# A change to a kernel

A Trainium2 kernel in raw Bass. Each change is traced through the code before it is run; then its result is given, and at the end why.

## The inputs

From the reference program:

~~~python
kernel_name = 'mk_decoder_preln_d2_seqx_r4_122df2'
~~~

The reference program's inputs, by name, type and shape:

~~~text
x: float32 [4, 512, 512]
fside_BxS2xS2_0: float32 [4, 512, 512]
ctx_1024: float32 [4, 512, 256]
fside_BxSx2_0: float32 [4, 512, 2]
L0_attn_conv_w: float32 [512, 1, 4]
L0_attn_conv_b: float32 [512]
L0_attn_xproj_w: float32 [160, 512]
L0_attn_dtproj_w: float32 [512, 128]
L0_attn_dtproj_b: float32 [512]
L0_attn_A_log: float32 [512, 16]
L0_attn_D_skip: float32 [512]
L0_ffn_W_router: float32 [512, 8]
L0_ffn_We_gate: float32 [8, 512, 352]
L0_ffn_We_up: float32 [8, 512, 352]
L0_ffn_We_down: float32 [8, 352, 512]
L0_ffn_Ws_gate: float32 [512, 704]
L0_ffn_Ws_up: float32 [512, 704]
L0_ffn_Ws_down: float32 [704, 512]
L1_attn_Wq: float32 [512, 2048]
L1_attn_Wk: float32 [512, 2048]
L1_attn_Wv: float32 [512, 2048]
L1_attn_conv_q_w: float32 [2048, 4]
L1_attn_conv_q_b: float32 [2048]
L1_attn_conv_k_w: float32 [2048, 4]
L1_attn_conv_k_b: float32 [2048]
L1_attn_conv_v_w: float32 [2048, 4]
L1_attn_conv_v_b: float32 [2048]
L1_attn_Wfa: float32 [512, 128]
L1_attn_Wfb: float32 [128, 2048]
L1_attn_A_log: float32 [16]
L1_attn_dt_bias: float32 [2048]
L1_attn_Wb: float32 [512, 16]
L1_attn_Wga: float32 [512, 128]
L1_attn_Wgb: float32 [128, 2048]
L1_attn_o_norm_w: float32 [128]
L1_attn_Wo: float32 [2048, 512]
L1_xattn_Wq: float32 [512, 512]
L1_xattn_Wkv: float32 [256, 1024]
L1_xattn_Wout: float32 [512, 512]
L1_xattn_bout: float32 [512]
L1_ffn_w1: float32 [1408, 512]
L1_ffn_w2: float32 [1408, 512]
L1_ffn_w3: float32 [512, 1408]
~~~

## The kernel

This version passes the check below. Parts that the changes do not touch are left out, as marked.

~~~python
from contextlib import ExitStack
import concourse.bass as bass
from concourse import mybir
F32 = mybir.dt.float32
BF16 = mybir.dt.bfloat16
U32 = mybir.dt.uint32
U16 = mybir.dt.uint16
I32 = mybir.dt.int32
ALU = mybir.AluOpType
ACT = mybir.ActivationFunctionType
AX = mybir.AxisListType.X
P = 128
B, S, D = 4, 512, 512
T = B * S
NT = T // P
DT = D // P
TPB = S // P
# ... lines 18 to 23 left out
    def sb(self, name, shape, dt=F32):
        return self.enter_context(self.nc.sbuf_tensor(f"{self.phase}_{name}", shape, dt))
    def ps(self, name, shape, dt=F32):
        return self.enter_context(self.nc.psum_tensor(f"{self.phase}_{name}", shape, dt))
    def sem(self, name):
        return self.nc.alloc_semaphore(f"{self.phase}_{name}")
# ... lines 30 to 59 left out
        turned = [sc.ps(f"turned{j}", [P, DT, P]) for j in range(2)]
# ... lines 61 to 130 left out
STATE, RANK, TAPS = 16, 128, 4
def selective_scan_layer(nc, g):
    UNITS = DT * STATE
    RING = 4
# ... lines 135 to 150 left out
        hT = sc.sb("hT", [P, DT, S])
# ... lines 152 to 362 left out
                    last = dve.tensor_scalar(d_diag[:, k, :], g["ident"][:], d_skip[:, k:k + 1], None, ALU.mult)
# ... lines 364 to 506 left out
def smooth_quant_layer(nc, g):
    KT = (DT, INNER // P)
    JOBS = [(b, lin) for lin in range(2) for b in range(B)]
    N = len(JOBS)
    PARTS_OF_JOB = 4
    HALF_ROWS = 2
    with Scope(nc, "sq_h") as outer:
        hT = outer.sb("hT", [P, DT, T])
        layer_norm(nc, g, "sq", hT)
        with Scope(nc, "sq") as sc:
# ... lines 517 to 574 left out
            with nc.Block() as block:
# ... lines 576 to 593 left out
                                last = pool.tensor_scalar(spread[:, i % 2, r, :], g["ones"][:], along[:, r:r + 1], None, ALU.mult)
# ... lines 595 to 728 left out
                def _(pe):
                    def scales(slot, i):
                        pass
                    def turn_rows(i, q):
# ... lines 733 to 735 left out
                        for r in range(HALF_ROWS):
                            at = slice((HALF_ROWS * h + r) * P, (HALF_ROWS * h + r + 1) * P)
# ... lines 738 to 776 left out
EXPERTS, TOP_K, HIDDEN = 8, 2, 352
HIDDEN_TILES = [(m, min(P, HIDDEN - m)) for m in range(0, HIDDEN, P)]
HT = len(HIDDEN_TILES)
SLOT_TILES = TOP_K * T // P + EXPERTS - 1
ROWS_RING = 4
def expert_layer(nc, g):
    with Scope(nc, "moe") as sc:
# ... lines 784 to 793 left out
        hT = sc.sb("hT", [P, 2, DT, P])
# ... lines 795 to 807 left out
        before = sc.sb("before", [P, P])
# ... lines 809 to 832 left out
        turned_ps = sc.ps("turned", [P, DT, P])
# ... lines 834 to 882 left out
        with nc.Block() as block:
            @block.sync
            def _(sp):
# ... lines 886 to 891 left out
                def load_down(i):
                    to = w_d[:, i % 2, :, :]
# ... lines 894 to 896 left out
                    src = g["w_down"][bass.ds(e, 1), :, :].rearrange("o h d -> (o h) d")
# ... lines 898 to 910 left out
                for j in range(NT, J):
# ... lines 912 to 923 left out
                    src = slot_rows[i] if kind == "slot" else h_rows[i]
# ... lines 925 to 1000 left out
            def _(dve):
# ... lines 1002 to 1040 left out
                def place_tokens():
# ... lines 1042 to 1054 left out
                    dve.tensor_tensor_scan(tiles_end[:], g["ones"][:, 0:EXPERTS], tiles[:], 0.0, ALU.mult, ALU.add)
                    dve.tensor_tensor_scan(number[:], g["ones"][:, 0:SLOT_TILES], g["ones"][:, 0:SLOT_TILES], -1.0, ALU.mult, ALU.add)
                    dve.drain()
                    shape = [P, SLOT_TILES, EXPERTS]
# ... lines 1059 to 1143 left out
            def _(pe):
# ... lines 1145 to 1153 left out
                def gates_ups(j, half, e):
                    kind = jobs[j][0]
                    to = (gate_ps, up_ps)[half][j % 2]
                    lo = half * HIDDEN
# ... lines 1158 to 1221 left out
HEADS, K = 16, 128
L2_EPS, O_EPS = 1e-6, 1e-5
CHUNK = P
CHUNKS = S // CHUNK
HALVES = [1, 2, 4, 8, 16, 32, 64]
SMALL = 16
BLOCKS = CHUNK // SMALL
# ... lines 1229 to 1234 left out
def delta_inputs(nc, g, neg_a, root_beta):
    PAD = 32
    RING = 4
    GROUPS = [(0, TPB), (TPB, NT)]
    with Scope(nc, "kda_in") as sc:
        hT = sc.sb("hT", [P, DT, T])
# ... lines 1241 to 1249 left out
        turned = [sc.ps(f"turned{j}", [P, DT, P]) for j in range(2)]
# ... lines 1251 to 1272 left out
        with nc.Block() as block:
# ... lines 1274 to 1296 left out
            def _(dve):
                def statistics(i):
                    lo, hi = GROUPS[i]
# ... lines 1300 to 1306 left out
                def invert(i):
                    lo, hi = GROUPS[i]
# ... lines 1309 to 1339 left out
            def _(act):
                def root(i):
                    lo, hi = GROUPS[i]
# ... lines 1343 to 1402 left out
def delta_heads(nc, g, neg_a, root_beta):
    NL = len(HALVES)
    N = HEADS * B
    GROUP = 4
    KEPT = 2 * GROUP
    UNIT_BLOCKS = CHUNKS * BLOCKS
    HALF = CHUNK // 2
    FIRST, SECOND = slice(0, HALF), slice(HALF, CHUNK)
    with Scope(nc, "delta_rule") as sc:
# ... lines 1412 to 1416 left out
        hT = sc.sb("hT", [P, 2, DT, S])
# ... lines 1418 to 1451 left out
        products = sc.sb("products", [2 * UNIT_BLOCKS, SMALL // 2 * SMALL // 2 * SMALL // 2])
# ... lines 1453 to 1496 left out
        v_copied = sc.sem("v_copied")
# ... lines 1498 to 1590 left out
        def block_rows(tile, p, c):
            lo = p * UNIT_BLOCKS + c * BLOCKS
            return tile[lo:lo + BLOCKS, 0:SMALL, :]
        with nc.Block() as block:
# ... lines 1595 to 1669 left out
            def _(pool):
# ... lines 1671 to 1716 left out
                def block_part(tile, s, row, col):
                    rows = tile[:].rearrange("q i j -> q (i j)").rearrange("q (b y) -> q b y", y=2 * s * (SMALL + 1))
                    lo = row * s * SMALL + col * s
                    return rows[:, :, lo:lo + s * SMALL].rearrange("q b (i j) -> q b i j", j=SMALL)[:, :, :, 0:s]
                def multiply(to, left, right, s):
                    pairs = SMALL // (2 * s)
                    prod = products[:, 0:pairs * s * s * s].rearrange("q (b a c k) -> q b a c k", b=pairs, a=s, c=s)
                    shape = [2 * UNIT_BLOCKS, s, s, s]
# ... lines 1725 to 1728 left out
                    width = s
# ... lines 1730 to 1760 left out
            def _(act):
                act.wait_ge(params_loaded, 16 * 8)
                act.wait_ge(eps_made, 1)
                def front(slot, n):
# ... lines 1765 to 1775 left out
                    if slot in (0, 1):
                        act.wait_ge(proj_done, PROJ * n + Q + slot + 1)
                        reach(act, state_ops_done, n - 1)
                        act.activation(qk[p][:, slot, :], flat(proj_ps[1 - slot]), ACT.Identity, bias=conv_b[slot][:, h:h + 1],
                                       scale=conv_w[slot][:, h, TAPS - 1:TAPS]).then_inc(first_tap, 1)
                    if slot in SILU_SLOTS:
# ... lines 1782 to 1785 left out
                        if i == 0:
                            reach(act, o_norm_done, n - 3)
                            act.activation(q_square[:, n % 4, :], qk[p][:, 0, :], ACT.Square, scale=O_EPS ** 0.5 * K).then_inc(squared, 1)
# ... lines 1789 to 1794 left out
                    elif slot == 6:
                        act.wait_ge(norm_ln, n + 1)
                        act.activation(k_scale[:], k_scale[:], ACT.Exp, scale=-0.5).then_inc(k_scale_done, 1)
                        act.wait_ge(softplus_done, n + 1)
                        reach(act, state_ops_done, n)
                        act.activation(prefix[:], lnu[:], ACT.Exp, scale=neg_a[:, h:h + 1]).then_inc(decay_done, 1)
                    if slot == V_OUT_SLOT:
                        act.wait_ge(v_projected, n + 1)
                        reach(act, v_turned, n - 1)
                        act.activation(v[p][:], flat(level_ps[0]), ACT.Identity, bias=conv_b[2][:, h:h + 1],
                                       scale=conv_w[2][:, h, TAPS - 1:TAPS]).then_inc(first_tap_v, 1)
                def middle(slot, n):
                    b, h, p = where(n)
                    if slot == 0:
                        act.wait_ge(k_turned, n + 1)
                        reach(act, to_state, CHUNKS * (n - 2))
                        act.activation(k_rows[n % 3][:], proj_ps[1][:], ACT.Copy).then_inc(bank_read[1], 1)
# ... lines 1812 to 1814 left out
                    elif slot == V_SLOT:
                        reach(act, to_state, CHUNKS * (n - 2))
                        act.wait_ge(v_turned, n + 1)
                        for c in range(CHUNKS):
                            last = act.activation(v_rows[n % 3][:, c, :], level_ps[1][:, c, :], ACT.Copy,
                                                  scale=root_beta[:, b * TPB + c, h:h + 1])
                        last.then_inc(v_copied, 1)
                def late(slot, n):
                    p = n % 2
                    if slot == GATE_SLOT:
                        act.wait_ge(gate_done, n + 1)
                        reach(act, o_ready, n - 1)
                        act.activation(gate[p][:], flat(proj_ps[1]), ACT.Tanh, scale=0.5).then_inc(bank_read[1], 1)
                    for i, (at, name, left, right, by, _, _) in enumerate(steps):
                        if at == slot and by == COPY_A:
                            act.wait_ge(inv_done, NS * n + i + 1)
                            if name == TURN_FIRST:
                                act.activation(first_T, inv_ps[i % 2][FIRST, :, FIRST], ACT.Copy).then_inc(inv_copied, 1)
                            elif name == CORNER_T:
                                act.activation(corner_T, inv_ps[i % 2][SECOND, :, FIRST], ACT.Copy).then_inc(inv_copied, 1)
                            elif name == CORNER:
                                act.activation(X[p][FIRST, :, SECOND], inv_ps[i % 2][FIRST, :, FIRST], ACT.Copy, scale=-1.0).then_inc(inv_copied, 1)
                            else:
                                act.activation(inv[name][:], inv_ps[i % 2][:], ACT.Copy).then_inc(inv_copied, 1)
                def back(slot, n):
                    if slot in VD_COPY_SLOTS:
# ... lines 1841 to 1843 left out
                        act.activation(vd[:], seq_ps[:, 1, :], ACT.Copy).then_inc(vd_copied, 1)
# ... lines 1845 to 1848 left out
                    elif slot == LN_SLOT:
                        act.wait_ge(o_norm_done, n + 1)
                        act.activation(o_inv[:], flat(seq_ps), ACT.Ln, bias=eps[:, 1:2], scale=1.0 / K).then_inc(o_ln, 1)
                    if slot == EXP_SLOT:
                        act.wait_ge(o_ln, n + 1)
                        act.activation(o_inv[:], o_inv[:], ACT.Exp, scale=-0.5).then_inc(o_inv_done, 1)
                pipeline(front, middle, late, back)
            @block.vector
            def _(dve):
# ... lines 1858 to 1862 left out
                def front(slot, n):
# ... lines 1864 to 1888 left out
                    def second_halves(i):
                        s = HALVES[i]
                        shape = [P, 2, S // (2 * s), s]
                        dve.tensor_tensor(qk_second[:, i % 2, :, :].rearrange("p j (n s) -> p j n s", s=s),
                                          qk[p][:].rearrange("p j (n two s) -> p j n two s", two=2, s=s)[:, :, :, 1, :],
                                          halves(prefix[:], s, 1).unsqueeze(1).to_broadcast(shape), ALU.mult).then_inc(second_ready, 1)
# ... lines 1895 to 1968 left out
                def late(slot, n):
                    p = n % 2
                    for i, (at, name, left, right, by, _, _) in enumerate(steps):
                        if at == slot and by != COPY_A:
# ... lines 1973 to 1975 left out
                            else:
                                dve.tensor_tensor(X[p][:], X[p][:], inv_ps[i % 2][:],
                                                  ALU.add if by == ADD else ALU.subtract).then_inc(inv_added, 1)
                def back(slot, n):
                    p = n % 2
                    if slot in RHS_SLOTS[1:]:
                        c = RHS_SLOTS.index(slot)
                        dve.wait_ge(from_state, (CHUNKS - 1) * n + c)
                        dve.tensor_tensor(rhs[:], v_rows[n % 3][:, c, :], seq_ps[:, 0, :], ALU.subtract).then_inc(rhs_done, 1)
# ... lines 1985 to 2000 left out
                def project(slot, n):
                    if slot == ADD_SLOT and n >= GROUP:
                        m = n - GROUP
                        xr = g["x"][:, m // HEADS * TPB + m % GROUP, :]
                        dve.wait_ge(out_done, m + 1)
                        dve.tensor_tensor(xr, xr, out_ps, ALU.add).then_inc(out_added, 1)
# ... lines 2007 to 2013 left out
            def _(pe):
                pe.wait_ge(masks_made, 1)
                def front(slot, n):
# ... lines 2017 to 2023 left out
                    if slot in (0, 1, V_PROJ_SLOT):
# ... lines 2025 to 2031 left out
                        to = flat(level_ps[0] if i == 2 else proj_ps[1 - i])
# ... lines 2033 to 2035 left out
                    if slot == NORM_K_SLOT:
                        pe.wait_ge(bank_read[0], 3 * n + 2)
                        pe.wait_ge(squared, 2 * n + 2)
                        pe.matmul(flat(proj_ps[0]), g["ones"][:], k_square[:], start=True, stop=True).then_inc(proj_done, 1)
                    if slot == LEVEL_SLOT:
                        pe.wait_ge(k_normed, n + 1)
                        pe.wait_ge(conv_v_done, n + 1)
                        for c in range(CHUNKS):
                            at = slice(c * CHUNK, (c + 1) * CHUNK)
                            last = pe.matmul(level_ps[0][:, c, :], qk[p][:, 1, at], qk[p][:, 0, at], start=True, stop=True)
                        last.then_inc(level_done, 1)
                    if LEVEL_SLOT <= slot < LEVEL_SLOT + 2 * NL and (slot - LEVEL_SLOT) % 2 == 0:
# ... lines 2048 to 2053 left out
                        for c in range(CHUNKS):
                            at = slice(c * CHUNK, (c + 1) * CHUNK)
# ... lines 2056 to 2099 left out
                def back(slot, n):
                    p = n % 2
                    if slot < 3 * CHUNKS:
                        c, part = divmod(slot, 3)
                        at = slice(c * CHUNK, (c + 1) * CHUNK)
                        last_state = state[:, (c + 1) % 2, :]
                        if part == 0 and c > 0:
# ... lines 2107 to 2109 left out
                            pe.matmul(seq_ps[:, 0, :], qk_state[n % 3][:, 1, at], last_state, start=True, stop=True).then_inc(from_state, 1)
                        elif part == 1:
                            if c == 0:
                                pe.wait_ge(inv_copied, NC * (n + 1))
                                reach(pe, out_added, n - GROUP)
                                pe.wait_ge(v_copied, n + 1)
# ... lines 2116 to 2119 left out
                        elif part == 2:
# ... lines 2121 to 2124 left out
                            if c > 0:
                                pe.matmul(o_ps[:, at], last_state, qk_state[n % 3][:, 0, at], start=True, stop=False)
                            pe.matmul(o_ps[:, at], vd[:], QT[n % 3][:, c, :], start=(c == 0), stop=True).then_inc(to_state, 1)
                    elif slot == NORM_SLOT:
                        pe.wait_ge(o_summed, n + 1)
                        pe.wait_ge(state_done, (CHUNKS - 1) * (n + 1))
                        pe.matmul(flat(seq_ps), g["ones"][:], o_square[:], start=True, stop=True).then_inc(o_norm_done, 1)
                def project(slot, n):
                    if slot == OUT_SLOT and n >= GROUP:
                        m = n - GROUP
                        t, base = m % GROUP, m // GROUP * GROUP
                        pe.wait_ge(o_ready, base + GROUP)
                        if n < N:
                            pe.wait_ge(o_ln, n + 1)
                        reach(pe, out_added, m)
                        for i in range(GROUP):
                            pe.wait_ge(wo_loaded, 16 * (base + GROUP))
                            last = pe.matmul(out_ps, o_kept[:, (base + i) % KEPT, t * P:(t + 1) * P], w_o[:, i, :],
                                             start=(i == 0), stop=(i == GROUP - 1))
                        last.then_inc(out_done, 1)
                def tail(slot, n):
                    back(slot, n)
                    project(slot, n)
                pipeline(front, middle, late, tail)
                for n in range(N, N + GROUP):
                    project(OUT_SLOT, n)
X_HEADS, X_DIM, CTX_DIM = 32, 16, 256
# ... lines 2152 to 2158 stand in the diff
TWO_PI = 6.283185307179586
TURN = [6.28125, 0.0019350051879882812, 3.019916050561733e-07]
HALF_PI, PI_BELOW = 1.5707963267948966, 3.1415925
def cross_attention_layer(nc, g):
    with Scope(nc, "xattn") as outer:
        v_tiles = outer.sb("v_tiles", [P, B, DT, TPB, P])
        with Scope(nc, "xattn_q") as inner:
            hT = inner.sb("hT", [P, DT, T])
            layer_norm(nc, g, "xattn", hT)
            cos = inner.sb("cos", [P, NT, ANGLES])
            sin = inner.sb("sin", [P, NT, ANGLES])
            rotary_tables(nc, g, cos, sin)
            project_qkv(nc, g, hT, v_tiles, cos, sin)
        attended = outer.sb("attended", [P, B, DT, S])
        sums = outer.sb("sums", [P, B, DT, HEADS_PER_TILE, TPB])
        attend(nc, g, v_tiles, attended, sums)
        project_attended(nc, g, attended, sums)
def rotary_tables(nc, g, cos, sin):
    with Scope(nc, "tables") as sc:
# ... lines 2178 to 2183 left out
        with nc.Block() as block:
# ... lines 2185 to 2189 left out
            def _(dve):
                dve.wait_ge(pos_loaded, 16)
                for f, freq in enumerate(FREQUENCIES):
# ... lines 2193 to 2196 left out
                dve.tensor_scalar(turns[:], turns[:], ROUND, None, ALU.subtract)
                for part in TURN:
                    dve.drain()
                    dve.scalar_tensor_tensor(angle[:], turns[:], -part, angle[:], ALU.mult, ALU.add)
                dve.drain()
                dve.tensor_scalar(angle[:], angle[:], PI_BELOW, -PI_BELOW, ALU.min, ALU.max)
                dve.drain()
                dve.scalar_tensor_tensor(quarter[:], angle[:], -1.0, angle[:], ALU.mult, ALU.max)
                dve.drain()
                dve.tensor_scalar(quarter[:], quarter[:], -1.0, HALF_PI, ALU.mult, ALU.add).then_inc(reduced, 1)
            @block.scalar
            def _(act):
                act.wait_ge(reduced, 1)
# ... lines 2210 to 2221 stand in the diff
        parts = sc.sb("parts", [P, 2, 2, PARTS, DT, S], BF16)
        q_ps = [sc.ps(f"q_ps{j}", [P, D]) for j in range(2)]
        k_ps = [sc.ps(f"k_ps{j}", [P, D]) for j in range(2)]
        v_ps = [sc.ps(f"v_ps{j}", [P, DT, P]) for j in range(2)]
# ... lines 2226 to 2232 stand in the diff
        turned = sc.sem("turned")
        first_done = sc.sem("first_done")
# ... lines 2235 to 2241 stand in the diff
            def _(sp):
                sp.sem_inc(qkv_done, 2)
                sp.sem_inc(v_copied, 2)
# ... lines 2245 to 2364 stand in the diff
    RING = 4
    GROUP = 4
    WEIGH_AT = 1
    COLS = 2 * X_DIM
    def head(j):
        return 2 * (j % GROUP) + j // GROUP
    with Scope(nc, "attend") as sc:
        bout = sc.sb("bout", [P, D])
        q_stack = sc.sb("q_stack", [P, RING, S], BF16)
        k_stack = sc.sb("k_stack", [P, RING, S], BF16)
        v_head = sc.sb("v_head", [P, H, TPB, COLS])
# ... lines 2376 to 2378 left out
        probsT = sc.sb("probsT", [P, H, TPB, S])
        scores = [sc.ps(f"scores{i}", [P, S]) for i in range(TPB)]
        turned = [sc.ps(f"turned{j}", [P, TPB, P]) for j in range(2)]
        out_ps = sc.ps("out_ps", [P, S])
        bout_loaded = sc.sem("bout_loaded")
        stack_loaded = [sc.sem(f"stack_loaded{s}") for s in range(RING)]
# ... lines 2385 to 2394 left out
        v_flat = v_tiles[:].rearrange("p b c i d -> p (b c) i d")
        out_flat = attended[:].rearrange("p b c s -> p (b c) s")
        sums_flat = sums[:].rearrange("p b c h i -> p (b c) h i")
        q_dram = g["parts_dram"][0].rearrange("e b c p s -> e (b c) p s")
        k_dram = g["parts_dram"][1].rearrange("e b c p s -> e (b c) p s")
        def steps(engine, step):
            for j in range(H):
                step(0, j, j == 0, False, True)
            with engine.Fori(1, N - 1) as n:
                for j in range(H):
                    step(n, j, False, False, False)
            for j in range(H):
                step(N - 1, j, False, j == H - 1, False)
        with nc.Block() as block:
            @block.sync
            def _(sp):
                sp.sem_inc(scores_done, RING * TPB)
                sp.sem_inc(exp_done, TPB)
                sp.sem_inc(weighed, 2)
                sp.sem_inc(sums_copied, 2)
                sp.dma_start(bout[:], g["bout"].rearrange("(o n) -> o n", o=1).to_broadcast([P, D])).then_inc(bout_loaded, 16)
                with sp.Fori(0, N) as n:
                    for j in range(H):
# ... lines 2418 to 2429 stand in the diff
                pool.drain()
                with pool.Fori(0, N) as n:
                    for j in range(H):
                        at = slice(head(j) * X_DIM, (head(j) + 1) * X_DIM)
                        to = slice(j // GROUP * X_DIM, (j // GROUP + 1) * X_DIM)
                        pool.wait_ge(weighed, n * 2 + j // GROUP + 1)
                        pool.tensor_copy(v_head[:, j, :, to], v_flat[:, n, :, at]).then_inc(v_ready, 1)
                pool.wait_ge(bout_loaded, 16)
                for t in range(NT):
                    pool.tensor_tensor(g["x"][:, t, :], g["x"][:, t, :], bout[:], ALU.add)
            @block.tensor
# ... lines 2441 to 2447 stand in the diff
                                  start=True, stop=True).then_inc(scores_done, 1)
                def turn(n, j, i):
                    m = n * H + j
                    pe.wait_ge(exp_done, TPB + TPB * (m + 1))
                    pe.wait_ge((even_copied, odd_copied)[i % 2], 2 * m + i // 2)
                    for q in range(TPB):
                        last = pe.transpose(turned[i % 2][:, q, :], probs[:, j % 2, q, i * P:(i + 1) * P], g["ident"][:])
                    last.then_inc(probs_turned, 1)
                def weigh(n, half, i):
                    m = n * H + half * GROUP + GROUP - 1
                    pe.wait_ge((even_copied, odd_copied)[i % 2], 2 * m + i // 2 + 1)
                    if i == 0:
                        pe.wait_ge(v_ready, m + 1)
                        if half == 0:
                            pe.wait_ge(out_copied, n)
                    for q in range(GROUP):
                        j = half * GROUP + q
                        last = pe.matmul(out_ps[q * COLS:(q + 1) * COLS, :], v_head[:, j, i, :], probsT[:, j, i, :],
                                         start=(half == 0 and i == 0), stop=(half == 1 and i == TPB - 1))
                    if i == TPB - 1:
                        last.then_inc(weighed, 1)
                def step(n, j, first, last, first_tile):
                    if first:
                        score(n, j)
                    if not last:
                        score(*((n, j + 1) if j + 1 < H else (n + 1, 0)))
# ... lines 2474 to 2485 left out
            def _(dve):
                def maximum(n, j, i):
                    m = n * H + j
                    dve.wait_ge(scores_done, RING * TPB + TPB * m + i + 1)
# ... lines 2490 to 2493 left out
                def step(n, j, first, last, first_tile):
                    m = n * H + j
# ... lines 2496 to 2498 left out
                    for i in range(TPB):
                        if not last:
                            maximum(*((n, j + 1) if j + 1 < H else (n + 1, 0)), i)
                        if i % 2 == 1:
# ... lines 2503 to 2505 left out
                            dve.tensor_copy(probsT[:, j, i, :], turned[1][:].rearrange("p a b -> p (a b)")).then_inc(odd_copied, 1)
# ... lines 2507 to 2513 left out
            def _(act):
# ... lines 2515 to 2520 left out
                def step(n, j, first, last, first_tile):
# ... lines 2522 to 2525 left out
                    for i in range(TPB):
                        if i % 2 == 0:
# ... lines 2528 to 2530 left out
                            act.activation(probsT[:, j, i, :], turned[0][:].rearrange("p a b -> p (a b)"),
                                           ACT.Copy).then_inc(even_copied, 1)
# ... lines 2533 to 2607 left out
FFN = 1408
FT = FFN // P
# ... lines 2610 to 2612 left out
def bitlinear_layer(nc, g):
    with Scope(nc, "ffn") as outer:
        h = outer.sb("h", [P, NT, D])
        wq = [outer.sb("w1q", [P, DT, FFN], BF16), outer.sb("w2q", [P, DT, FFN], BF16), outer.sb("w3q", [P, FT, D], BF16)]
        w_mean = outer.sb("w_mean", [P, 3])
        with Scope(nc, "ternary") as sc:
# ... lines 2619 to 2623 left out
            part = sc.sb("part", [P, 3])
# ... lines 2625 to 2637 left out
            with nc.Block() as block:
# ... lines 2639 to 2650 left out
                def _(act):
# ... lines 2652 to 2654 left out
                    for i in range(3):
                        act.wait_ge(w_loaded[i], 16)
                        act.activation(flat_weights(i), w[:, i, :], ACT.Abs, accum_out=part[:, i:i + 1]).then_inc(part_done, 1)
                        if i > 0:
                            act.wait_ge(inv_ready, i)
                            act.activation(w[:, i - 1, :], w[:, i - 1, :], ACT.Identity, bias=round_up[:, 0:1],
                                           scale=inv[:, i - 1:i]).then_inc(rounded_up, 1)
                    act.wait_ge(inv_ready, 3)
                    act.wait_ge(part_done, 3)
                    act.activation(w[:, 2, :], w[:, 2, :], ACT.Identity, bias=round_up[:, 0:1], scale=inv[:, 2:3]).then_inc(rounded_up, 1)
                @block.tensor
                def _(pe):
                    for i in range(3):
                        pe.wait_ge(part_done, i + 1)
                        pe.matmul(total[i][:], g["ones"][:], part[:, i:i + 1], start=True, stop=True).then_inc(total_done, 1)
# ... lines 2670 to 2703 left out
        with Scope(nc, "ternary_ffn") as sc:
# ... lines 2705 to 2740 left out
            with nc.Block() as block:
# ... lines 2742 to 2750 left out
                def _(dve):
                    def quantize(t, p):
# ... lines 2753 to 2762 left out
                        dve.tensor_scalar(xq[:], rounded[:], ROUND, None, ALU.subtract).then_inc(xq_done, 1)
                    def activate(t, p):
# ... lines 2765 to 2780 left out
                        dve.tensor_scalar(aq[:], act_rounded[:], ROUND, None, ALU.subtract).then_inc(aq_done, 1)
# ... lines 2782 to 2798 left out
                def _(pe):
# ... lines 2800 to 2817 left out
                    def step(t, p, first, last_step):
# ... lines 2819 to 2821 left out
                        for c, (lo, n) in enumerate(FFN_CHUNKS):
# ... lines 2823 to 2825 left out
                            for i, to in ((0, gate_ps), (1, up_ps)):
                                for k in range(DT):
                                    last = pe.matmul(to[buffer(p, c)][:, 0:n], xqT[:, p, k, :], wq[i][:, k, lo:lo + n],
# ... lines 2829 to 2839 left out
                def _(act):
                    def copy_act(t):
                        act.wait_ge(aq_turned, t + 1)
                        act.wait_ge(out_done, t)
                        act.activation(aqT[:], aq_ps[:, 0:FT, :], ACT.Copy).then_inc(aq_copied, 1)
                    def copy(t, p):
                        act.wait_ge(xq_turned, t + 1)
                        act.activation(xqT[:, p, :, :], xq_ps[:], ACT.Copy).then_inc(xq_copied, 1)
                    def step(t, p, first, last):
                        if first:
                            copy(t, p)
                        for c, (lo, n) in enumerate(FFN_CHUNKS):
# ... lines 2852 to 2856 left out
                            act.activation(silu[:, j, 0:n], gate_ps[j][:, 0:n], ACT.Silu,
                                           scale=scales[:, p, 0:1]).then_inc(silu_done, 1)
# ... lines 2859 to 2865 left out
def program(nc, arrays, phases):
    g = {name.removeprefix("in_"): nc.dram_tensor(name, a.shape, mybir.dt.from_np(a.dtype), kind="ExternalInput").ap()
         for name, a in arrays.items()}
    out = nc.dram_tensor("out_0_dram", (B, S, D), F32, kind="ExternalOutput").ap()
    g["out_dram"] = out.rearrange("b s d -> (b s) d")
    g["h_dram"] = nc.dram_tensor("h_dram", (T, D), F32).ap()
    g["slots_dram"] = nc.dram_tensor("slots_dram", (SLOT_TILES * P, D), F32).ap()
    g["y_dram"] = nc.dram_tensor("y_dram", (SLOT_TILES * P, D), F32).ap()
    g["bc_dram"] = nc.dram_tensor("bc_dram", (2 * STATE, T), F32).ap()
    g["beta_dram"] = nc.dram_tensor("beta_dram", (HEADS, T), F32).ap()
    g["hT_dram"] = nc.dram_tensor("hT_dram", (B, P, DT, S), F32).ap()
# ... lines 2877 to 2883 stand in the diff
        g["ident16"] = sc.sb("ident16", [P, P], BF16)
        g["ones"] = sc.sb("ones", [P, P])
        g["x_loaded"] = [sc.sem(f"x_loaded{b}") for b in range(B)]
        load_constants(nc, g)
        for phase in phases:
            with nc.cleanup_on_exit():
                phase(nc, g)
def lay_out(inputs):
    import numpy as np
    def turned(name):
        return np.ascontiguousarray(np.swapaxes(np.asarray(inputs[name]), -1, -2))
    def plain(name, *shape):
        return np.ascontiguousarray(np.asarray(inputs[name]).reshape(shape or np.shape(inputs[name])))
# ... lines 2897 to 2900 left out
    return {
# ... lines 2902 to 2904 left out
        "in_xproj_wT": turned("L0_attn_xproj_w"),
        "in_dtproj_wT": turned("L0_attn_dtproj_w"),
# ... lines 2907 to 2909 left out
        "in_gate_up_T": turned("fside_BxS2xS2_0"),
        "in_down_T": turned("ctx_1024"),
# ... lines 2912 to 2951 left out
~~~

## The check

Each version is built for the chip and then run in the instruction-level simulator with its race detector on. The run must end, and the outputs must be finite and agree with the reference within bounds. A version can fail by a data race, a semaphore race, a deadlock, NaN or inf, wrong values, a read of memory that it has not written, or a refusal by the build. The simulator fills memory that was never written with NaN and refuses most reads of bytes that still belong to an earlier tile.

## Change 1, to the kernel above

~~~diff
--- before.py
+++ after.py
@@ -2152,7 +2152,7 @@
 AXES, HALF = 2, 4
 ANGLES = AXES * HALF
 PARTS = 3
-PART_PAIRS = [(a, b) for a in range(PARTS) for b in range(PARTS) if a + b < 2 * PARTS - 2]
+PAIRS = PARTS * PARTS - 1
 FREQUENCIES = [10000.0 ** (-i / HALF) for i in range(HALF)]
 HEADS_PER_TILE = P // X_DIM
 CT = CTX_DIM // P
@@ -2210,12 +2210,10 @@
                 act.activation(cos[:], quarter[:].rearrange("p t a f -> p t (a f)"), ACT.Sin)
                 act.activation(sin[:], angle[:].rearrange("p t a f -> p t (a f)"), ACT.Sin)
 def project_qkv(nc, g, hT, v_tiles, cos, sin):
-    BODY = 2 * TPB
     with Scope(nc, "qkv") as sc:
         wq = sc.sb("wq", [P, DT, D])
         wkv = sc.sb("wkv", [P, CT, 2 * D])
-        h_tile = sc.sb("h_tile", [P, 2, DT, P])
-        ctx_tile = sc.sb("ctx_tile", [P, 2, CT, P])
+        ctx = sc.sb("ctx", [P, 2, CT, S])
         products = sc.sb("products", [P, 2, 4, D // 2])
         rotated = sc.sb("rotated", [P, 2, D])
         rest = sc.sb("rest", [P, 2, DT, P])
@@ -2226,7 +2224,6 @@
         turned_ps = [sc.ps(f"turned{i}", [P, DT, P]) for i in range(2)]
         w_loaded = sc.sem("w_loaded")
         ctx_loaded = [sc.sem(f"ctx_loaded{j}") for j in range(2)]
-        h_copied = sc.sem("h_copied")
         qkv_done = sc.sem("qkv_done")
         v_copied = sc.sem("v_copied")
         rotated_done = sc.sem("rotated_done")
@@ -2235,7 +2232,7 @@
         rest_done = sc.sem("rest_done")
         second_done = sc.sem("second_done")
         parts_done = sc.sem("parts_done")
-        parts_stored = sc.sem("parts_stored")
+        parts_stored = [sc.sem(f"parts_stored{j}") for j in range(2)]
         SCALES = (float(X_DIM) ** -0.5, 1.0)
         with nc.Block() as block:
             @block.sync
@@ -2245,120 +2242,111 @@
                 sp.sem_inc(rotated_done, 4)
                 sp.dma_start(wq[:], g["wq"].rearrange("(k p) n -> p k n", p=P)).then_inc(w_loaded, 16)
                 sp.dma_start(wkv[:], g["wkv"].rearrange("(k p) n -> p k n", p=P)).then_inc(w_loaded, 16)
-                with sp.Fori(0, B // 2) as bb:
-                    for half in range(2):
-                        for i in range(TPB):
-                            sp.wait_ge(qkv_done, bb * BODY + half * TPB + i + 1)
-                            sp.dma_start(ctx_tile[:, i % 2, :, :], g["ctx_T"][2 * bb + half].rearrange("(k p) t -> p k t", p=P)[
-                                :, :, i * P:(i + 1) * P]).then_inc(ctx_loaded[i % 2], 16)
+                for b in range(B):
+                    if b >= 2:
+                        sp.wait_ge(qkv_done, 2 + TPB * (b - 1))
+                    sp.dma_start(ctx[:, b % 2, :, :], g["ctx_T"][b].rearrange("(k p) t -> p k t", p=P)).then_inc(ctx_loaded[b % 2], 16)
                 sp.wait_ge(w_loaded, 32)
                 for j in range(2):
-                    sp.wait_ge(ctx_loaded[j], 16 * NT // 2)
+                    sp.wait_ge(ctx_loaded[j], 16 * B // 2)
             @block.gpsimd
             def _(pool):
-                with pool.Fori(0, B // 2) as bb:
-                    for half in range(2):
-                        for i in range(TPB):
-                            for w in range(2):
-                                n = 2 * (bb * BODY + half * TPB + i) + w
-                                at = slice(i * P, (i + 1) * P)
-                                pool.wait_ge(rest_done, n + 1)
-                                pool.tensor_tensor(parts[:, half, w, 1, :, at], rest[:, w, :, :],
-                                                   g["ones"][:].unsqueeze(1).to_broadcast([P, DT, P]), ALU.mult).then_inc(second_done, 1)
-                                pool.wait_ge(second_done, n + 1)
-                                pool.tensor_tensor(parts[:, half, w, 2, :, at], rest[:, w, :, :], parts[:, half, w, 1, :, at],
-                                                   ALU.subtract).then_inc(parts_done, 1)
-                        pool.wait_ge(parts_done, 2 * (bb * BODY + (half + 1) * TPB))
+                for t in range(NT):
+                    b, i = divmod(t, TPB)
+                    at = slice(i * P, (i + 1) * P)
+                    for w in range(2):
+                        n = 2 * t + w
+                        pool.wait_ge(rest_done, n + 1)
+                        pool.tensor_tensor(parts[:, b % 2, w, 1, :, at], rest[:, w, :, :],
+                                           g["ones"][:].unsqueeze(1).to_broadcast([P, DT, P]), ALU.mult).then_inc(second_done, 1)
+                        pool.wait_ge(second_done, n + 1)
+                        pool.tensor_tensor(parts[:, b % 2, w, 2, :, at], rest[:, w, :, :], parts[:, b % 2, w, 1, :, at],
+                                           ALU.subtract).then_inc(parts_done, 1)
+                    if i == TPB - 1:
+                        pool.wait_ge(parts_done, 2 * (t + 1))
                         for w in range(2):
-                            for at, pair in enumerate(PART_PAIRS):
-                                pool.dma_start(g["parts_dram"][w, at, bass.ds(2 * bb + half, 1)].rearrange("o c p s -> p (o c) s"),
-                                               parts[:, half, w, pair[w], :, :]).then_inc(parts_stored, 16)
-                pool.wait_ge(parts_stored, 16 * 2 * len(PART_PAIRS) * B)
+                            for part in range(PARTS):
+                                pool.dma_start(g["parts_dram"][w, part, b].rearrange("c p s -> p c s"),
+                                               parts[:, b % 2, w, part, :, :]).then_inc(parts_stored[b % 2], 16)
+                for j in range(2):
+                    pool.wait_ge(parts_stored[j], 16 * 2 * PARTS * B // 2)
             @block.scalar
             def _(act):
-                with act.Fori(0, B // 2) as bb:
-                    def copy_h(i):
-                        t = bb * BODY + i
-                        act.wait_ge(qkv_done, t + 1)
-                        act.activation(h_tile[:, i % 2, :, :], hT[:, :, bass.ds(t * P, P)], ACT.Copy).then_inc(h_copied, 1)
-                    copy_h(0)
-                    for i in range(BODY):
-                        t = bb * BODY + i
-                        half, at = i // TPB, slice(i % TPB * P, (i % TPB + 1) * P)
-                        if i + 1 < BODY:
-                            copy_h(i + 1)
-                        act.wait_ge(qkv_done, 2 + t + 1)
-                        act.activation(v_tiles[:, bass.ds(2 * bb + half, 1), :, i % TPB, :].rearrange("p o c d -> p (o c) d"),
-                                       v_ps[i % 2][:], ACT.Copy).then_inc(v_copied, 1)
-                        for w in range(2):
-                            act.wait_ge(turned, 2 * t + w + 1)
-                            act.wait_ge(parts_stored, 16 * 2 * len(PART_PAIRS) * (2 * bb + half - 1 if half else 2 * bb))
-                            act.activation(parts[:, half, w, 0, :, at], turned_ps[w][:], ACT.Copy, scale=SCALES[w]).then_inc(first_done, 1)
+                for t in range(NT):
+                    b, i = divmod(t, TPB)
+                    at = slice(i * P, (i + 1) * P)
+                    act.wait_ge(qkv_done, 2 + t + 1)
+                    act.activation(v_tiles[:, b, :, i, :], v_ps[t % 2][:], ACT.Copy).then_inc(v_copied, 1)
+                    for w in range(2):
+                        act.wait_ge(turned, 2 * t + w + 1)
+                        if b >= 2:
+                            act.wait_ge(parts_stored[b % 2], 16 * 2 * PARTS * (b // 2))
+                        act.activation(parts[:, b % 2, w, 0, :, at], turned_ps[w][:], ACT.Copy, scale=SCALES[w]).then_inc(first_done, 1)
             @block.tensor
             def _(pe):
                 pe.wait_ge(w_loaded, 32)
-                with pe.Fori(0, B // 2) as bb:
-                    def project(i):
-                        t, j = bb * BODY + i, i % 2
-                        pe.wait_ge(h_copied, t + 1)
-                        pe.wait_ge(ctx_loaded[j], 16 * (bb * BODY // 2 + i // 2 + 1))
-                        pe.wait_ge(v_copied, t + 1)
-                        pe.wait_ge(rotated_done, 2 * t + 2)
+                def project(t):
+                    b, i = divmod(t, TPB)
+                    j, at = t % 2, slice(i * P, (i + 1) * P)
+                    if i == 0:
+                        pe.wait_ge(ctx_loaded[b % 2], 16 * (b // 2 + 1))
+                    pe.wait_ge(v_copied, t + 1)
+                    pe.wait_ge(rotated_done, 2 * t + 2)
+                    for k in range(DT):
+                        pe.matmul(q_ps[j][:], hT[:, k, t * P:(t + 1) * P], wq[:, k, :], start=(k == 0), stop=(k == DT - 1))
+                    for to, lo in ((k_ps[j][:], 0), (v_ps[j][:].rearrange("p c d -> p (c d)"), D)):
+                        for k in range(CT):
+                            last = pe.matmul(to, ctx[:, b % 2, k, at], wkv[:, k, lo:lo + D],
+                                             start=(k == 0), stop=(k == CT - 1))
+                    last.then_inc(qkv_done, 1)
+                project(0)
+                for t in range(NT):
+                    if t + 1 < NT:
+                        project(t + 1)
+                    for w in range(2):
+                        pe.wait_ge(rotated_done, 4 + 2 * t + w + 1)
+                        if t > 0:
+                            pe.wait_ge(rest_done, 2 * (t - 1) + w + 1)
                         for k in range(DT):
-                            pe.matmul(q_ps[j][:], h_tile[:, j, k, :], wq[:, k, :], start=(k == 0), stop=(k == DT - 1))
-                        for to, lo in ((k_ps[j][:], 0), (v_ps[j][:].rearrange("p c d -> p (c d)"), D)):
-                            for k in range(CT):
-                                last = pe.matmul(to, ctx_tile[:, j, k, :], wkv[:, k, lo:lo + D],
-                                                 start=(k == 0), stop=(k == CT - 1))
-                        last.then_inc(qkv_done, 1)
-                    project(0)
-                    for i in range(BODY):
-                        if i + 1 < BODY:
-                            project(i + 1)
-                        for w in range(2):
-                            n = 2 * (bb * BODY + i) + w
-                            pe.wait_ge(rotated_done, 4 + n + 1)
-                            pe.wait_ge(rest_done, 2 * (bb * BODY + i))
-                            for k in range(DT):
-                                last = pe.transpose(turned_ps[w][:, k, :], rotated[:, w, k * P:(k + 1) * P], g["ident"][:])
-                            last.then_inc(turned, 1)
+                            last = pe.transpose(turned_ps[w][:, k, :], rotated[:, w, k * P:(k + 1) * P], g["ident"][:])
+                        last.then_inc(turned, 1)
             @block.vector
             def _(dve):
-                with dve.Fori(0, B // 2) as bb:
-                    def rotate(i, w):
-                        t = bb * BODY + i
-                        src = (q_ps, k_ps)[w][i % 2]
-                        shape = [P, X_HEADS, ANGLES]
-                        pairs = src[:].rearrange("p (h f two) -> p h f two", h=X_HEADS, two=2)
-                        outs = rotated[:, w, :].rearrange("p (h f two) -> p h f two", h=X_HEADS, two=2)
-                        prod = [products[:, w, a, :].rearrange("p (h f) -> p h f", h=X_HEADS) for a in range(4)]
-                        c = cos[:, bass.ds(t, 1), :].to_broadcast(shape)
-                        s = sin[:, bass.ds(t, 1), :].to_broadcast(shape)
-                        dve.wait_ge(qkv_done, 2 + t + 1)
-                        dve.tensor_tensor(prod[0], pairs[:, :, :, 0], c, ALU.mult)
-                        dve.tensor_tensor(prod[1], pairs[:, :, :, 1], s, ALU.mult)
-                        dve.tensor_tensor(prod[2], pairs[:, :, :, 0], s, ALU.mult)
-                        dve.tensor_tensor(prod[3], pairs[:, :, :, 1], c, ALU.mult)
-                        dve.drain()
+                def rotate(t, w):
+                    src = (q_ps, k_ps)[w][t % 2]
+                    shape = [P, X_HEADS, ANGLES]
+                    pairs = src[:].rearrange("p (h f two) -> p h f two", h=X_HEADS, two=2)
+                    outs = rotated[:, w, :].rearrange("p (h f two) -> p h f two", h=X_HEADS, two=2)
+                    prod = [products[:, w, a, :].rearrange("p (h f) -> p h f", h=X_HEADS) for a in range(4)]
+                    c = cos[:, t:t + 1, :].to_broadcast(shape)
+                    s = sin[:, t:t + 1, :].to_broadcast(shape)
+                    dve.wait_ge(qkv_done, 2 + t + 1)
+                    dve.tensor_tensor(prod[0], pairs[:, :, :, 0], c, ALU.mult)
+                    dve.tensor_tensor(prod[1], pairs[:, :, :, 1], s, ALU.mult)
+                    dve.tensor_tensor(prod[2], pairs[:, :, :, 0], s, ALU.mult)
+                    dve.tensor_tensor(prod[3], pairs[:, :, :, 1], c, ALU.mult)
+                    dve.drain()
+                    if t > 0:
                         dve.wait_ge(turned, 2 * t)
-                        dve.tensor_tensor(outs[:, :, :, 0], prod[0], prod[1], ALU.subtract)
-                        dve.tensor_tensor(outs[:, :, :, 1], prod[2], prod[3], ALU.add).then_inc(rotated_done, 1)
-                    def split(i, w):
-                        n = 2 * (bb * BODY + i) + w
-                        at = slice(i % TPB * P, (i % TPB + 1) * P)
-                        dve.wait_ge(first_done, n + 1)
-                        dve.wait_ge(parts_done, 2 * (bb * BODY + i))
-                        dve.scalar_tensor_tensor(rest[:, w, :, :], turned_ps[w][:], SCALES[w], parts[:, i // TPB, w, 0, :, at],
-                                                 ALU.mult, ALU.subtract).then_inc(rest_done, 1)
-                    for i in range(BODY):
+                    dve.tensor_tensor(outs[:, :, :, 0], prod[0], prod[1], ALU.subtract)
+                    dve.tensor_tensor(outs[:, :, :, 1], prod[2], prod[3], ALU.add).then_inc(rotated_done, 1)
+                def split(t, w):
+                    b, i = divmod(t, TPB)
+                    at = slice(i * P, (i + 1) * P)
+                    dve.wait_ge(first_done, 2 * t + w + 1)
+                    if t > 0:
+                        dve.wait_ge(parts_done, 2 * (t - 1) + w + 1)
+                    dve.scalar_tensor_tensor(rest[:, w, :, :], turned_ps[w][:], SCALES[w], parts[:, b % 2, w, 0, :, at],
+                                             ALU.mult, ALU.subtract).then_inc(rest_done, 1)
+                for t in range(NT):
+                    for w in range(2):
+                        rotate(t, w)
+                    if t > 0:
                         for w in range(2):
-                            rotate(i, w)
-                        if i > 0:
-                            for w in range(2):
-                                split(i - 1, w)
-                    for w in range(2):
-                        split(BODY - 1, w)
-                    dve.drain()
+                            split(t - 1, w)
+                for w in range(2):
+                    split(NT - 1, w)
+                dve.drain()
 def attend(nc, g, v_tiles, attended, sums):
     H = HEADS_PER_TILE
     N = B * DT
@@ -2418,12 +2406,16 @@
                         s = j % RING
                         at = slice(head(j) * X_DIM, (head(j) + 1) * X_DIM)
                         sp.wait_ge(scores_done, TPB * (n * H + j + 1))
-                        for stack, source in ((q_stack, q_dram), (k_stack, k_dram)):
-                            sp.dma_start(stack[:, s, :], source[:, bass.ds(n, 1), at, :].rearrange(
+                        for a in range(PARTS):
+                            width = PARTS if a < PARTS - 1 else PARTS - 1
+                            lo, hi = a * PARTS * X_DIM, (a * PARTS + width) * X_DIM
+                            sp.dma_start(q_stack[lo:hi, s, :], q_dram[a:a + 1, bass.ds(n, 1), at, :].rearrange(
+                                "e o d s -> (e o) d s").to_broadcast([width, X_DIM, S])).then_inc(stack_loaded[s], 16)
+                            sp.dma_start(k_stack[lo:hi, s, :], k_dram[0:width, bass.ds(n, 1), at, :].rearrange(
                                 "e o d s -> (e o) d s")).then_inc(stack_loaded[s], 16)
                 sp.wait_ge(bout_loaded, 16)
                 for s in range(RING):
-                    sp.wait_ge(stack_loaded[s], 16 * 2 * N * H // RING)
+                    sp.wait_ge(stack_loaded[s], 16 * 2 * PARTS * N * H // RING)
             @block.gpsimd
             def _(pool):
                 pool.memset(v_head[:], 0.0)
@@ -2441,7 +2433,7 @@
             def _(pe):
                 def score(n, j):
                     m, s = n * H + j, j % RING
-                    pe.wait_ge(stack_loaded[s], 16 * 2 * (n * (H // RING) + j // RING + 1))
+                    pe.wait_ge(stack_loaded[s], 16 * 2 * PARTS * (n * (H // RING) + j // RING + 1))
                     for i in range(TPB):
                         pe.wait_ge(exp_done, TPB * m + i + 1)
                         pe.matmul(scores[i][:], q_stack[:, s, i * P:(i + 1) * P], k_stack[:, s, :],
@@ -2877,7 +2869,7 @@
     g["small_dram"] = nc.dram_tensor("small_dram", (2, (CHUNKS * CHUNK * SMALL + SMALL) * BLOCKS), F32).ap()
     g["solved_dram"] = nc.dram_tensor("solved_dram", (2, (CHUNKS * CHUNK * SMALL + SMALL) * BLOCKS), F32).ap()
     g["fg_dram"] = nc.dram_tensor("fg_dram", (B, P, 2, S), F32).ap()
-    g["parts_dram"] = nc.dram_tensor("parts_dram", (2, len(PART_PAIRS), B, DT, P, S), BF16).ap()
+    g["parts_dram"] = nc.dram_tensor("parts_dram", (2, PARTS, B, DT, P, S), BF16).ap()
     with Scope(nc, "main") as sc:
         g["x"] = sc.sb("x_rows", [P, NT, D])
         g["ident"] = sc.sb("ident", [P, P])
~~~

### Trace

1. The diff, in order.
   - `PART_PAIRS` becomes the number `PAIRS`.
   - `h_tile`, `ctx_tile` and `h_copied` go. `ctx` [P, 2, CT, S] arrives.
   - `parts_stored` becomes two semaphores.
   - SP loads one whole batch of context per DMA.
   - Pool, ACT, PE and DVE are unrolled over `t` in 0..15, with changed waits on `rest_done`, `parts_done`, `turned` and `parts_stored`.
   - `parts_dram` shrinks from 8 pair slots to 3 part slots.
   - `attend` builds each stack slot with six DMAs, and the `stack_loaded` counts are multiplied by PARTS.

2. Space. `ctx` takes 2·2·512·4 = 8192 B. The removed tiles took 4096 + 2048 B, so growth is 2048 B.
   - Live tiles: x, v_tiles and hT 98304; constants and cos/sin 2304; wq, wkv, ctx and products 32768; rotated and rest 8192; parts 49152.
   - The printed tiles sum to 190720 B, against about 208 KiB (212992 B) usable by the Trainium skill's page on SBUF. PSUM still holds eight one-bank tiles.

3. Start of the block. Does PE still start after SP's seeding, now that `h_copied` is gone? `project(0)` waits `v_copied >= 1` and `rotated_done >= 2`. Neither ACT nor DVE can increment these before `qkv_done` reaches 3, and PE has not contributed yet. SP's increments must therefore come first, with `rotated_done` last. Later waits rest on seeds of 2, 2 and 4 already present.

4. Context slots. b=0 and b=1 load slots 0 and 1 at once.
   - b=2 waits `qkv_done >= 2 + 4*1 = 6`, which is four projections, so every read of batch 0 has ended. b=3 waits 10, which is eight projections.
   - PE waits 16, 16, 32, 32 on `ctx_loaded[b % 2]` at i=0. The second DMA on a semaphore is issued only after PE has passed the 16, so the two never overlap in flight. SP's last wait is 16·4//2 = 32, which matches.

5. Operands of `project`. `hT[:, k, t*P:(t+1)*P]` is a static [128,128] F32 SBUF operand. `layer_norm` fills hT before this block, and nothing in this block writes it. `ctx[:, b % 2, k, at]` is also [128,128], with the same contraction as before. Outputs are 512 fp32 wide, one bank each.

6. PSUM reuse in `project(t)`. For t=2, `v_copied >= 3` means the copy of tile 0 is done. `rotated_done >= 6` means both rotations of tile 0 are done. Those are the previous users of the j=0 banks. For t=15 the waits are 16 and 32, which means 14 v copies and 28 rotations, so tile 13 is finished. The banks are free.

7. Transposes and `rotated`. At t=1, w=0, PE waits `rotated_done >= 7` and `rest_done >= 1`; at w=1 it waits 8 and 2.
   - Could it write turned_ps[w] while ACT or DVE reads it? `split(0, w)` is the DVE reader and itself waits `first_done`, so ACT's read ended earlier. The other w is a different bank.
   - `rotate(1, w)` waits `turned >= 2` before writing `rotated`, so both transposes of tile 0 have read it.

8. `rest` reuse. `split(1, 0)` waits `parts_done >= 1`, and `split(1, 1)` waits 2. Pool's n=0 second instruction raises the count to 1 after reading `rest[:, 0]`. It had waited `second_done >= 1`, so the first reader ended too. At t=15, w=1 the wait is 30, which is n=29, tile 14 w=1. The tighter count names exactly the last reader.

9. Cycle check. DVE runs rotate(t), then split(t-1). Rotate(t) needs transposes of t-1, which need splits of t-2; those were issued after rotate(t-1). ACT's v copy of t follows its part writes of t-1, which need transposes of t-1, and PE issues those before project(t+1). Project(t+1) needs only v copy t-1. At t=0 and at the final splits of 15 no wait asks for work issued later, so no cycle appears.

10. `parts` slot reuse. At b=2 ACT waits `parts_stored[0] >= 96`, all six DMAs of batch 0. At b=3 it waits 96 on the other semaphore, so batch 1 cannot fill in for batch 0.
    - Do Pool's writes of parts 1 and 2 lack a store wait? They wait `rest_done`, which follows `first_done`, which follows ACT's store wait. The chain covers them.
    - Batch 2's stores follow `parts_done >= 24`, after that ACT wait. The final wait is 16·2·3·4//2 = 192, two batches of 96.

11. Stores. Source is [P, DT, S] and destination `c p s -> p c s`, both BF16, so no cast. All three part slots are written for each w and b, and Pool waits for both semaphores before leaving. Later reads of e=0..2 are all backed.

12. Stack rows. a=0 gives width 3, rows 0:48; a=1 gives 48:96; a=2 gives width 2, rows 96:128. All 128 rows are filled.
    - q rows repeat part a, and k rows run parts 0..width-1. The old list order was (0,0),(0,1),(0,2),(1,0)…(2,1), eight pairs without (2,2), so the pairing is identical.
    - The new step-0 dimension is on the source. The Trainium skill's page on DMA allows a source to repeat. Counts agree: 3·16·512 = 48·512, and the passing version already paired a 2-D stack with a 3-D source. DMA destinations starting at partition 48 are not engine operands.

13. Six DMAs share `stack_loaded[s]`. Could an early completion of a later round fill the count? The skill warns of partial counts. Round m is issued after `scores_done >= 4*(m+1)` with a seed of 16, meaning head m-4 is scored; PE scored it only after the full 96 of that round. For n=0, j=4, PE waits 192; the last is 96·(15·2+2) = 3072, equal to SP's 16·2·3·16·8//4. The same wait protects the slot being overwritten.

14. DVE's `products[:, w]` reuse keeps the old body order: rotate both w, split both, rotate again, with the drain before the dependent reads. The Fori drain boundary was not needed inside the old eight-tile body either, and the seams at t=8 look like any other t. Other uses of `PART_PAIRS` could stand only in left-out lines; every printed one is replaced.

15. Weighing. No count, slot or row is off in the printed lines. The riskiest new access is the six-part fill of a stack slot read by `score`, closed by `pe.wait_ge(stack_loaded[s], 16 * 2 * PARTS * (...))` together with SP's `scores_done` wait. Residual risk is the builder's handling of the broadcast source with a dynamic index. The forecast is a pass.

Verdict before the run: it passes the check (chance of passing: 88 in 100).

### Result

The version passed the check. It also gave the right result on a Trainium2 chip.

## Why change 1 passed

A near version failed with a semaphore race:

~~~text
SemaphoreRace: Pool (I-48847) increments semaphore 124:qkv_parts_stored from 96 to 112 and is not ordered after Activation (I-48986)'s wait for it >= 96, which can be met by Pool (I-48808) (incremented it to 16), Pool (I-48809) (incremented it to 32), Pool (I-48810) (incremented it to 48), Pool (I-48811) (incremented it to 64), Pool (I-48812) (incremented it to 80), Pool (I-48813) (incremented it to 96) and also by Pool (I-48809) (incremented it to 32), Pool (I-48810) (incremented it to 48), Pool (I-48811) (incremented it to 64), Pool (I-48812) (incremented it to 80), Pool (I-48813) (incremented it to 96) and this update: on hardware the wait may pass after either.
~~~

From that version to this one:

~~~diff
--- before.py
+++ after.py
@@ -2233,5 +2233,5 @@
         second_done = sc.sem("second_done")
         parts_done = sc.sem("parts_done")
-        parts_stored = sc.sem("parts_stored")
+        parts_stored = [sc.sem(f"parts_stored{j}") for j in range(2)]
         SCALES = (float(X_DIM) ** -0.5, 1.0)
         with nc.Block() as block:
@@ -2268,6 +2268,7 @@
                             for part in range(PARTS):
                                 pool.dma_start(g["parts_dram"][w, part, b].rearrange("c p s -> p c s"),
-                                               parts[:, b % 2, w, part, :, :]).then_inc(parts_stored, 16)
-                pool.wait_ge(parts_stored, 16 * 2 * PARTS * B)
+                                               parts[:, b % 2, w, part, :, :]).then_inc(parts_stored[b % 2], 16)
+                for j in range(2):
+                    pool.wait_ge(parts_stored[j], 16 * 2 * PARTS * B // 2)
             @block.scalar
             def _(act):
@@ -2280,5 +2281,5 @@
                         act.wait_ge(turned, 2 * t + w + 1)
                         if b >= 2:
-                            act.wait_ge(parts_stored, 16 * 2 * PARTS * (b - 1))
+                            act.wait_ge(parts_stored[b % 2], 16 * 2 * PARTS * (b // 2))
                         act.activation(parts[:, b % 2, w, 0, :, at], turned_ps[w][:], ACT.Copy, scale=SCALES[w]).then_inc(first_done, 1)
             @block.tensor
~~~

Reuse of a `parts` slot could most easily have broken. ACT refills `parts[:, b % 2, ...]` for batch 2 while batch 1's stores may be in flight.

The near version had one `parts_stored`, and ACT waited `>= 16 * 2 * PARTS * (b - 1)`, 96 at b=2. Its message says that 96 can be met by the six increments from I-48808 to I-48813, or by five of them plus I-48847. I-48847 is likely batch 1's first store, which nothing orders after ACT's wait. One of batch 0's six stores could therefore still be reading its slot.

This version increments `parts_stored[b % 2]` and waits `16 * 2 * PARTS * (b // 2)`: 96 on semaphore 0 at b=2 and 96 on semaphore 1 at b=3. Batch 2's stores follow `parts_done >= 24`, which follows ACT's writes and so its wait. No later increment can fill the count, and Pool's last waits are 192 each.

The deciding rule, that a wait must not be met by different sets of increments, comes from the message. The Trainium skill's page on DMA gives the hardware reason: a shared semaphore's count can fill before the earlier transfer has landed. The near version on a chip: not run.

The trace in hindsight. Step 10 decided it: "batch 1 cannot fill in for batch 0" is exactly what the near version's message shows going wrong without two semaphores.

A false step: step 9 says "Project(t+1) needs only v copy t-1". `project(t + 1)` also waits `rotated_done >= 2 * t + 4`, the rotations of tile t-1, and `ctx_loaded` at a batch's first tile. Those rotations precede rotate(t) on DVE, and the context load needs only earlier projections, so no cycle follows.

Steps 2, 5 and 14 rest partly on left-out lines: other live tiles, `layer_norm`, and remaining uses of `PART_PAIRS`. The result settles these, and also step 15's doubt about the broadcast source with a dynamic index.

To carry over. When stores from two alternating buffer slots are counted, check at each reuse wait whether the other slot's stores, unordered with that wait, can supply part of the count; a semaphore per slot closes this only if the slot's next stores follow the wait or the completion of the stores it counts.
